# Gram/edge phase tail and batch-norm set-up of the next phase: accumulation closing, weight splitting, and order of the first group's work

A Trainium2 kernel in raw Bass, reviewed for correctness before it was run.

## The reference

~~~python
import numpy as np
import jax
import jax.numpy as jnp
def _softmax(x, axis=-1):
    return jax.nn.softmax(x, axis=axis)
def _gelu(x):
    return jax.nn.gelu(x, approximate=True)
def _silu(x):
    return jax.nn.silu(x)
def _sigmoid(x):
    return jax.nn.sigmoid(x)
def _layernorm(x, axis=-1, eps=1e-05):
    m = jnp.mean(x, axis=axis, keepdims=True)
    v = jnp.var(x, axis=axis, keepdims=True)
    return (x - m) / jnp.sqrt(v + eps)
def _scatter_add(tgt, idx, src, axis=0):
    return tgt.at[idx].add(src)
def _segment_sum(src, seg, n):
    return jax.ops.segment_sum(src, seg, n)
kernel_name = 'mk_gnn_preln_d2_gnn_r64_19785d'
def setup_inputs(seed: int=0):
    np.random.seed(seed)
    _w = jnp.asarray
    def _rec_inputs():
        import jax
        import jax.numpy as jnp
        _gk = jax.random.key(seed)
        x = -0.0002117 + 1 * jax.random.normal(jax.random.fold_in(_gk, 1), (50000, 256), jnp.float32)
        src = jax.random.randint(jax.random.fold_in(_gk, 2), (12500,), 0, 50000, jnp.int32)
        dst = jnp.minimum((50000 * jax.random.uniform(jax.random.fold_in(_gk, 3), (12500,)) ** 2.0).astype(jnp.int32), 49999)
        _o = jnp.argsort(dst, stable=True)
        src = src[_o]
        dst = dst[_o]
        edge_attr_256 = -5.16925e-05 + 1.00005 * jax.random.normal(jax.random.fold_in(_gk, 13), (12500, 256), jnp.float32)
        return (x, src, dst, edge_attr_256)
    x, src, dst, edge_attr_256 = _rec_inputs()
    def _L0_gnn_setup():
        import jax, jax.numpy as jnp
        import numpy as np
        N_NODES = 100000
        N_EDGES = 6250
        C = 256
        NUM_GRAPHS = 64
        EPS = 1e-05
        key = jax.random.key(seed)
        ks = jax.random.split(key, 12)
        x = jax.random.normal(ks[0], (N_NODES, C), dtype=jnp.float32)
        edge_index = jax.random.randint(ks[1], (2, N_EDGES), 0, N_NODES, dtype=jnp.int32)
        edge_attr = jax.random.normal(ks[2], (N_EDGES, C), dtype=jnp.float32)
        batch = jnp.sort(jax.random.randint(ks[3], (N_NODES,), 0, NUM_GRAPHS, dtype=jnp.int32))
        s1 = 1.0 / np.sqrt(C)
        s2 = 1.0 / np.sqrt(2 * C)
        W1 = jax.random.normal(ks[4], (C, 2 * C), dtype=jnp.float32) * s1
        b1 = jnp.zeros((2 * C,), dtype=jnp.float32)
        bn_gamma = jnp.ones((2 * C,), dtype=jnp.float32)
        bn_beta = jnp.zeros((2 * C,), dtype=jnp.float32)
        W2 = jax.random.normal(ks[5], (2 * C, C), dtype=jnp.float32) * s2
        b2 = jnp.zeros((C,), dtype=jnp.float32)
        ln_w = jnp.ones((C,), dtype=jnp.float32)
        ln_b = jnp.zeros((C,), dtype=jnp.float32)
        gn_w = jnp.ones((C,), dtype=jnp.float32)
        gn_b = jnp.zeros((C,), dtype=jnp.float32)
        gn_ms = jnp.ones((C,), dtype=jnp.float32)
        return dict(x=x, edge_index=edge_index, edge_attr=edge_attr, batch=batch, W1=W1, b1=b1, bn_gamma=bn_gamma, bn_beta=bn_beta, W2=W2, b2=b2, ln_w=ln_w, ln_b=ln_b, gn_w=gn_w, gn_b=gn_b, gn_ms=gn_ms)
    _L0_gnn_all = _L0_gnn_setup()
    _L0_gnn_in = {k: v for k, v in _L0_gnn_all.items() if k in ('W1', 'b1', 'bn_gamma', 'bn_beta', 'W2', 'b2', 'ln_w', 'ln_b', 'gn_w', 'gn_b', 'gn_ms')}
    del _L0_gnn_all
    def _L1_gnn_setup():
        import jax, jax.numpy as jnp
        import numpy as np
        N_NODES = 10000
        N_EDGES = 5000
        D = 256
        key = jax.random.key(seed)
        k_x, k_w, k_m, k_s, k_d = jax.random.split(key, 5)
        x = jax.random.normal(k_x, (N_NODES, D), dtype=jnp.float32)
        W = jax.random.normal(k_w, (D, D), dtype=jnp.float32)
        M = jax.random.normal(k_m, (D, D), dtype=jnp.float32)
        edge_src = jax.random.randint(k_s, (N_EDGES,), 0, N_NODES, dtype=jnp.int64)
        edge_dst = jax.random.randint(k_d, (N_EDGES,), 0, N_NODES, dtype=jnp.int64)
        return {'x': x, 'W': W, 'M': M, 'edge_src': edge_src, 'edge_dst': edge_dst}
    _L1_gnn_all = _L1_gnn_setup()
    _L1_gnn_in = {k: v for k, v in _L1_gnn_all.items() if k in ('W', 'M')}
    del _L1_gnn_all
    return {'x': x, 'src': src, 'dst': dst, 'edge_attr_256': edge_attr_256, 'L0_gnn_W1': _L0_gnn_in['W1'], 'L0_gnn_b1': _L0_gnn_in['b1'], 'L0_gnn_bn_gamma': _L0_gnn_in['bn_gamma'], 'L0_gnn_bn_beta': _L0_gnn_in['bn_beta'], 'L0_gnn_W2': _L0_gnn_in['W2'], 'L0_gnn_b2': _L0_gnn_in['b2'], 'L0_gnn_ln_w': _L0_gnn_in['ln_w'], 'L0_gnn_ln_b': _L0_gnn_in['ln_b'], 'L0_gnn_gn_w': _L0_gnn_in['gn_w'], 'L0_gnn_gn_b': _L0_gnn_in['gn_b'], 'L0_gnn_gn_ms': _L0_gnn_in['gn_ms'], 'L1_gnn_W': _L1_gnn_in['W'], 'L1_gnn_M': _L1_gnn_in['M']}
def reference(x, src, dst, edge_attr_256, L0_gnn_W1, L0_gnn_b1, L0_gnn_bn_gamma, L0_gnn_bn_beta, L0_gnn_W2, L0_gnn_b2, L0_gnn_ln_w, L0_gnn_ln_b, L0_gnn_gn_w, L0_gnn_gn_b, L0_gnn_gn_ms, L1_gnn_W, L1_gnn_M):
    import jax
    import jax.numpy as jnp
    def _L0_gnn_ref(x, edge_index, edge_attr, batch, W1, b1, bn_gamma, bn_beta, W2, b2, ln_w, ln_b, gn_w, gn_b, gn_ms):
        import jax, jax.numpy as jnp
        import numpy as np
        N_NODES = 100000
        N_EDGES = 6250
        C = 256
        NUM_GRAPHS = 64
        EPS = 1e-05
        src, dst = (edge_index[0], edge_index[1])
        msg = jax.nn.relu(x[src] + edge_attr)
        agg = jnp.zeros_like(x).at[dst].add(msg)
        h = x + agg
        h = h @ W1 + b1
        mu = jnp.mean(h, axis=0)
        var = jnp.mean((h - mu) ** 2, axis=0)
        h = (h - mu) / jnp.sqrt(var + EPS) * bn_gamma + bn_beta
        h = jax.nn.relu(h) @ W2 + b2
        cnt = jax.ops.segment_sum(jnp.ones((h.shape[0],), h.dtype), batch, NUM_GRAPHS)
        denom = jnp.maximum(cnt, 1.0) * C
        mean_g = jax.ops.segment_sum(h.sum(axis=1), batch, NUM_GRAPHS) / denom
        h = h - mean_g[batch][:, None]
        var_g = jax.ops.segment_sum((h * h).sum(axis=1), batch, NUM_GRAPHS) / denom
        h = h * jax.lax.rsqrt(var_g + EPS)[batch][:, None] * ln_w + ln_b
        cnt_c = jnp.maximum(cnt, 1.0)[:, None]
        mean = jax.ops.segment_sum(h, batch, NUM_GRAPHS) / cnt_c
        out = h - mean[batch] * gn_ms
        var2 = jax.ops.segment_sum(out * out, batch, NUM_GRAPHS) / cnt_c
        out = out * jax.lax.rsqrt(var2 + EPS)[batch] * gn_w + gn_b
        out = jax.nn.relu(out)
        return x + out
    def _L1_gnn_ref(x, W, M, edge_src, edge_dst):
        import jax, jax.numpy as jnp
        import numpy as np
        N_NODES = 10000
        N_EDGES = 5000
        D = 256
        self_term = x @ W
        msg = x @ M
        agg = jax.ops.segment_sum(msg[edge_src], edge_dst, num_segments=x.shape[0])
        return jax.nn.relu(self_term + agg)
    edge_index = jnp.stack([src, dst])
    batch0 = jnp.zeros((50000,), jnp.int32)
    h = jnp.maximum(_layernorm(x, axis=-1), 0.0)
    x = x + _L0_gnn_ref(h, edge_index, edge_attr_256, batch0, L0_gnn_W1, L0_gnn_b1, L0_gnn_bn_gamma, L0_gnn_bn_beta, L0_gnn_W2, L0_gnn_b2, L0_gnn_ln_w, L0_gnn_ln_b, L0_gnn_gn_w, L0_gnn_gn_b, L0_gnn_gn_ms)
    h = jnp.maximum(_layernorm(x, axis=-1), 0.0)
    x = x + _L1_gnn_ref(h, L1_gnn_W, L1_gnn_M, src, dst)
    return x
_drawn_inputs = setup_inputs
def setup_inputs(seed=0):
    import zlib
    import numpy as np
    out = dict(_drawn_inputs(seed))
    spreads = {'L0_gnn_b1': (0.0, 2.0),
     'L0_gnn_bn_gamma': (1.0, 0.2),
     'L0_gnn_bn_beta': (0.0, 0.276),
     'L0_gnn_b2': (0.0, 0.573),
     'L0_gnn_ln_w': (1.0, 0.6),
     'L0_gnn_ln_b': (0.0, 0.767),
     'L0_gnn_gn_w': (1.0, 0.2),
     'L0_gnn_gn_b': (0.0, 0.1),
     'L0_gnn_gn_ms': (1.0, 0.2)}
    factors = {}
    for name, (base, spread) in spreads.items():
        noise = np.random.default_rng([zlib.crc32(name.encode()), seed]).standard_normal(out[name].shape)
        drawn = base * np.exp(spread * noise) if base else spread * noise
        out[name] = jnp.asarray(drawn.astype(out[name].dtype))
    for name, factor in factors.items():
        out[name] = (out[name] * factor).astype(out[name].dtype)
    return out
~~~

## The kernel before

This version passed the check below.

Parts that the change does not touch are left out, as marked.

~~~python
import concourse.bass as bass
from concourse import mybir
from contextlib import ExitStack
import math
FP32 = mybir.dt.float32
FP32R = mybir.dt.float32r
I32 = mybir.dt.int32
ALU = mybir.AluOpType
ACT = mybir.ActivationFunctionType
NODES, CH, HID, EDGES = 50000, 256, 512, 12500
P = 128
T = 4
GC = P * T
WHOLE = NODES // GC
NG = WHOLE + 1
LAST = (NODES - WHOLE * GC) // T
COLS = NG * T
UW, RU = 24, 8
KC = CH // P
HC = HID // P
EP = P - 1
ET = -(-EDGES // EP)
EREST = EDGES - EP * (ET - 1)
ST = -(-EDGES // P)
SREST = EDGES - P * (ST - 1)
NO_ROW = 1 << 20
EPS = 1e-5
CA = CH + 16
# ... lines 29 to 31 left out
def ring(at, size):
    k, u, r, n = at
    assert n % size == 0
    return u % size, r * (n // size) + u // size
def is_int(k):
    return isinstance(k, int)
def inside(at, n):
# ... lines 39 to 67 left out
GU, EU = 6, 6
EH = EU // 2
AHEAD = 9
# ... lines 71 to 90 left out
def gnn_kernel(nc, x, src, dst, edge_attr, W1, b1, bn_gamma, bn_beta, W2, b2, ln_w, ln_b,
               gn_w, gn_b, gn_ms, W, M, out):
    sum_table = nc.dram_tensor("sum_table", (ET * P, CH), FP32, kind="Internal").ap()
    id_table = nc.dram_tensor("id_table", (P * COLS, 1), I32, kind="Internal").ap()
    dst_table = nc.dram_tensor("dst_table", (ET * P,), I32, kind="Internal").ap()
    sorted_src = nc.dram_tensor("sorted_src", (ST * P, 1), I32, kind="Internal").ap()
    sorted_dst = nc.dram_tensor("sorted_dst", (ST * P, 1), I32, kind="Internal").ap()
    sorted_attr = nc.dram_tensor("sorted_attr", (ST * P, CH), FP32, kind="Internal").ap()
    xy_table = nc.dram_tensor("xy_table", (NG, P, 2, T * CH), FP32, kind="Internal").ap()
    x1_table = nc.dram_tensor("x1_table", (NODES, CH), FP32, kind="Internal").ap()
    x1d_table = nc.dram_tensor("x1d_table", (ET * P, CH), FP32, kind="Internal").ap()
    with ExitStack() as ctx:
        def sb(name, shape, dt=FP32, scope=ctx, side="left"):
            size = 4 * math.prod(shape[1:])
            return scope.enter_context(nc.sbuf_tensor(name, shape, dt, side=side, align_bytes=512 if size >= 512 else 64))
        weights = ctx.enter_context(ExitStack())
        phase = []
        def sem(name):
            phase.append(nc.alloc_semaphore(name))
# ... lines 110 to 114 left out
        bank = [ctx.enter_context(nc.psum_tensor(f"bank{i}", [P, 512], FP32)) for i in range(2)]
        pair = [ctx.enter_context(nc.psum_tensor(f"pair{i}", [P, 2, 512], FP32)) for i in range(3)]
# ... lines 117 to 150 left out
        SC = 8
        CW = ST * P // SC
# ... lines 153 to 203 left out
        eadd_done = sem("eadd_done")
        msg_done = sem("msg_done")
        tot_made = sem("tot_made")
        tot_kept = sem("tot_kept")
        carried = sem("carried")
        q_done = sem("q_done")
        corr_done = sem("corr_done")
        ones_made = sem("ones_made")
        index_made = sem("index_made")
        spots_made = sem("spots_made")
        spot_parts = sem("spot_parts")
        split_loaded = sem("split_loaded")
        split_done = sem("split_done")
        G, B = bank[0], (bank[1], pair[2][:, 1, :])
        tot_ps = pair[0][:, 0, 0:CH]
        GH = 3
        with ExitStack() as scope, nc.Block() as block:
            zeros = sb("zeros", [P, 512], scope=scope)
            vec_rows = sb("vec_rows", [24, P], scope=scope)
            dst_f = sb("dst_f", [P, ET], scope=scope)
            last_of = sb("last_of", [P, ET], scope=scope)
            once_last = sb("once_last", [P, ET], scope=scope)
            carry_key = sb("carry_key", [P, ET], scope=scope)
            edge_id = sb("edge_id", [P, ET], I32, scope=scope)
            no_rows = sb("no_rows", [P, COLS], I32, scope=scope)
# ... lines 229 to 275 left out
            def _(sp):
# ... lines 277 to 284 left out
                def edge(at):
# ... lines 286 to 298 left out
                    if inside(at, ET):
                        t = at[0]
                        s, _ = ring(at, EU)
                        sp.wait_ge(tot_kept, t + 1)
                        sp.dma_start(sum_table[bass.ds(t * P, P), :], e_tot[:, s, 0:CH]).then_inc(sum_out[s], 16)
                group((0, 0, 0, GU))
                sp.wait_ge(pads, 1)
# ... lines 306 to 327 left out
                for k in range(4, GU):
                    group((k, k, 0, GU))
                sp.dma_start(W1s[:], W1.rearrange("(k p) n -> p k n", p=P)).then_inc(split_loaded, 16)
                sp.dma_start(W2s[:], W2.rearrange("(k p) n -> p k n", p=P)).then_inc(split_loaded, 16)
                sp.wait_ge(dst_out, 16)
                sp.wait_ge(index_made, 1)
                for k in range(GU, AHEAD):
                    group((k, k % GU, k // GU, GU))
# ... lines 336 to 343 left out
            def _(pool):
# ... lines 345 to 348 left out
                def edge(t):
# ... lines 350 to 352 left out
                    pool.indirect_dma_start(e_s[:, s, :], None, x[:, :],
                                            bass.IndirectOffsetOnAxis(ap=index[:, t, 0:1], axis=0),
                                            bounds_check=NODES - 1, oob_is_err=False).then_inc(sd_in[s], 16)
                    pool.indirect_dma_start(e_d[:, s, :], None, x[:, :],
                                            bass.IndirectOffsetOnAxis(ap=index[:, t, 1:2], axis=0),
                                            bounds_check=NODES - 1, oob_is_err=False).then_inc(sd_in[s], 16)
                    if t == 0:
                        pool.wait_ge(ids_clear, 16)
                        pool.wait_ge(spots_made, 1)
                    pool.indirect_dma_start(id_table[:, :],
                                            bass.IndirectOffsetOnAxis(ap=spot[:, t:t + 1], axis=0),
                                            index[:, t, 3:4], None,
                                            bounds_check=P * COLS - 1, oob_is_err=False).then_inc(id_out[s], 16)
                pool.memset(ident[:], 0.0).then_inc(ident_zero, 1)
                pool.wait_ge(ident_zero, 1)
                pool.affine_select(out=ident[:], in_=ident[:], compare_op=ALU.not_equal, fill=1.0, base=0,
# ... lines 369 to 371 left out
                with pool.If(pool.value_load(unsorted[0:1, 0:1], min_val=0, max_val=1) > 0):
# ... lines 373 to 376 left out
                    for j, table in enumerate((src, dst)):
                        pool.dma_start(edge_pairs[:, 0:ST - 1, j], table[0:full].rearrange("(t p) -> p t", p=P),
                                       allow_slow_non_contiguous=True).then_inc(keys_loaded, 16)
                        pool.dma_start(edge_pairs[0:SREST, ST - 1, j:j + 1],
                                       table[full:EDGES].rearrange("(p a) -> p a", a=1),
                                       allow_slow_non_contiguous=True).then_inc(keys_loaded, 16)
                    for c in range(SC):
                        if c > 0:
# ... lines 385 to 389 left out
                    def move(t, n):
# ... lines 391 to 401 left out
                        pool.indirect_dma_start(sorted_attr[:, :], where, attr_tile[:], None,
                                                bounds_check=ST * P - 1, oob_is_err=False).then_inc(attr_out, 16)
                        for j, table in enumerate((sorted_src, sorted_dst)):
                            pool.indirect_dma_start(table[:, :], where, pair_tile[:, j:j + 1], None,
# ... lines 406 to 412 left out
                    pool.wait_ge(pairs_out, 32 * ST)
                pool.wait_ge(index_made, 1)
                for t in range(ET):
                    edge(t)
# ... lines 417 to 421 left out
            def _(act):
# ... lines 423 to 453 left out
                def edge(at):
# ... lines 455 to 457 left out
                    if inside(five, ET):
# ... lines 459 to 463 left out
                        after(act, sum_out[s], 16 * used)
                        act.activation(e_tot[:, s, 0:CH], tot_ps, ACT.Copy).then_inc(tot_kept, 1)
                        carry(back(five, -1), False)
                    one = back(at, 1)
# ... lines 468 to 489 left out
                for v, n in ((b1, 4), (bn_gamma, 4), (bn_beta, 4), (b2, 2), (ln_w, 2), (ln_b, 2),
                             (gn_w, 2), (gn_b, 2), (gn_ms, 2)):
                    act.dma_start(vec_rows[row:row + n, :], v.rearrange("(t p) -> t p", p=P)).then_inc(vec_loaded, 16)
                    row += n
                act.dma_start(Ws[:], W.rearrange("(k p) n -> p k n", p=P)).then_inc(loaded, 16)
# ... lines 495 to 497 left out
            def _(dve):
# ... lines 499 to 601 left out
                dve.memset(eps[:], EPS)
                dve.memset(zeros[:], 0.0).then_inc(consts, 1)
                group((0, 0, 0, GU))
                dve.wait_ge(ones_made, 1)
# ... lines 606 to 610 left out
                dve.wait_ge(falls_turned, 1)
                dve.reduce_max(any_fall[:], pair[1][0:1, 1, 0:ET], axis=mybir.AxisListType.X).then_inc(falls_made, 1)
                dve.wait_ge(falls_made, 3)
                dve.tensor_copy(unsorted[:], any_fall[:]).then_inc(flag_made, 1)
# ... lines 615 to 659 left out
                dve.memset(prev_last[:, 0:1], -1.0)
                dve.tensor_copy(prev_last[:, 1:ET], pair[1][:, 1, 0:ET - 1]).then_inc(idx_chain, 1)
                dve.wait_ge(idx_chain, 1)
                dve.tensor_copy(index[:, :, 0], src_f[:])
# ... lines 664 to 682 left out
                dve.scalar_tensor_tensor(out=once_last[:], in0=last_of[:], scalar=0.5, in1=real_edge[:],
                                         op0=ALU.mult, op1=ALU.mult).then_inc(index_made, 1)
                dve.wait_ge(index_made, 1)
                node = index[:, :, 2]
                dve.tensor_scalar(parts[:, 0, :], node, 2, P - 1, ALU.logical_shift_right, ALU.bitwise_and)
                dve.tensor_scalar(parts[:, 1, :], node, 9, 2, ALU.logical_shift_right, ALU.logical_shift_left)
                dve.tensor_scalar(parts[:, 2, :], node, T - 1, None, ALU.bitwise_and)
                dve.tensor_scalar(parts[:, 3, :], node, 16, 16, ALU.logical_shift_right,
                                  ALU.logical_shift_left).then_inc(spot_parts, 1)
                dve.wait_ge(spot_parts, 1)
                dve.scalar_tensor_tensor(out=parts[:, 0, :], in0=parts[:, 0, :], scalar=float(COLS),
                                         in1=parts[:, 1, :], op0=ALU.mult, op1=ALU.add)
                dve.tensor_tensor(parts[:, 2, :], parts[:, 2, :], parts[:, 3, :], ALU.add).then_inc(spot_parts, 1)
                dve.wait_ge(spot_parts, 2)
                dve.tensor_tensor(spot[:], parts[:, 0, :], parts[:, 2, :], ALU.add).then_inc(spots_made, 1)
                for k in range(2, GU):
                    group((k, k, 0, GU))
                dve.wait_ge(split_loaded, 32)
                dve.tensor_copy(W1h[:], W1s[:])
                dve.tensor_copy(W2h[:], W2s[:]).then_inc(split_done, 1)
                dve.wait_ge(split_done, 1)
                dve.tensor_tensor(W1l[:], W1s[:], W1h[:].bitcast(FP32), ALU.subtract)
                dve.tensor_tensor(W2l[:], W2s[:], W2h[:].bitcast(FP32), ALU.subtract)
                dve.wait_ge(index_made, 1)
                for k in range(GU, AHEAD):
                    group((k, k % GU, k // GU, GU))
                mixed_rounds(dve, group, edge, 2, 6)
                dve.wait_ge(vec_turned, 1)
                dve.tensor_copy(vec[:], pair[2][:, 0, 0:24])
            @block.tensor
            def _(pe):
                pe.wait_ge(consts, 1)
                pe.matmul(G[:, :], zeros[:, 0:P], zeros[:, 0:512], start=True, stop=False, skip_group_check=True)
                for b in B:
                    pe.matmul(b[:, :], zeros[:, 0:P], zeros[:, 0:512], start=True, stop=False, skip_group_check=True)
                pe.wait_ge(ones_made, 1)
                def add(o, a, b):
                    return pe.matmul(o, a, b, start=False, stop=False, skip_group_check=True)
                def group(at):
                    at = back(at, 3)
                    if not inside(at, NG):
                        return
                    k = at[0]
                    s, _ = ring(at, GH)
                    p, n = group_shape(k)
                    pe.wait_ge(h_done, k + 1)
                    for j in range(n):
                        h = hr[0:p, s, j, 0:CH + 1]
                        add(G[:, 0:CH + 1], h[:, 0:P], h)
                        last = add(G[:, CH + 1:CH + 2 + P], h[:, P:CH], h[:, P:CH + 1])
                    last.then_inc(gram_done, 1)
                def edge(at):
                    seven = back(at, 7)
                    if inside(seven, ET):
                        t = seven[0]
                        s, _ = ring(seven, EU)
                        pe.wait_ge(q_done, t + 1)
                        q = e_q[:, s, 0:CH + 1]
                        add(B[0][:, 0:CH + 1], e_tot[:, s, 0:P], q)
                        add(B[1][:, 0:CH + 1], e_tot[:, s, P:CH], q).then_inc(corr_done, 1)
                    four = back(at, 4)
                    if inside(four, ET):
                        t = four[0]
                        s, _ = ring(four, EU)
                        pe.wait_ge(carried, t + 1)
                        pe.matmul(tot_ps, e_sel[:, s, :], e_hs[:, s, :], start=True,
                                  stop=True).then_inc(tot_made, 1)
                pe.wait_ge(ident_made, 1)
                pe.wait_ge(falls_made, 2)
                pe.transpose(pair[1][0:1, 1, 0:ET], falls[:, P:P + 1], ident[0:ET, 0:ET]).then_inc(falls_turned, 1)
                pe.wait_ge(falls_made, 3)
                pe.wait_ge(rows_float, 1)
                for j in range(3):
                    pe.transpose(pair[1][:, 0, j * P:j * P + ET], rows_f[:, j, :], ident[0:ET, 0:ET])
                pe.matmul(pair[1][:, 1, 0:ET], rows_f[:, 1, P - 1:P].broadcast_to([ET, P]), ident[0:ET, 0:ET],
                          start=True, stop=True).then_inc(turned, 1)
                for k in range(AHEAD):
                    group((k, k % GU, k // GU, GU))
                mixed_rounds(pe, group, edge, 3, 7)
                pe.wait_ge(vec_loaded, 16 * 9)
                pe.transpose(pair[2][:, 0, 0:24], vec_rows[:], ident[0:24, 0:24]).then_inc(vec_turned, 1)
                pe.matmul(G[:, :], zeros[:, 0:P], zeros[:, 0:512], start=False, stop=True, skip_group_check=True)
                for b in B:
                    pe.matmul(b[:, :], zeros[:, 0:P], zeros[:, 0:512], start=False, stop=True, skip_group_check=True)
        def turn_over(pe, target, times):
            for _ in range(times):
                pe.matmul(target, ident[:], Ws[:].rearrange("p a b -> p (a b)"), start=True, stop=True)
        next_phase()
        c0 = sem("c0")
        d_copied = sem("d_copied")
        d_made = sem("d_made")
        t_made = sem("t_made")
        wt_made = sem("wt_made")
        q_made = sem("q_made")
        var_made = sem("var_made")
        sdev_made = sem("sdev_made")
        N = float(NODES)
        bn_ready = sem("bn_ready")
        NU = 4
        AU = 2
        KEPT = 2 * NU
        MOST = NG - 7
        NPEEL = KEPT // NU + 2
        kept = ctx.enter_context(ExitStack())
        xy_kept = sb("xy_kept", [P, KEPT, 2, T * CH], scope=kept)
        def stays(k):
            return is_int(k) and k < KEPT
        x2_in = [sem(f"x2_in{s}") for s in range(NU)]
        a2_in = [sem(f"a2_in{s}") for s in range(AU)]
        y_out = [sem(f"y_out{s}") for s in range(AU)]
        xh_out = [sem(f"xh_out{s}") for s in range(NU)]
        blank_made = sem("blank_made")
        slots_clear = sem("slots_clear")
        a2_clear = sem("a2_clear")
# ... lines 797 to 810 left out
        with ExitStack() as scope, nc.Block() as block:
# ... lines 812 to 818 left out
            WT = r32[:].rearrange("p a b -> p (a b)")[:, 2 * CH:2 * CH + KC * HID].rearrange(
# ... lines 820 to 830 left out
            def _(sp):
                def step(at):
# ... lines 833 to 855 left out
                    if inside(at, ET):
                        if is_int(at[0]) and at[0] == 0:
                            sp.wait_ge(blank_made, 1)
                        sp.dma_start(x1d_table[bass.ds(at[0] * P, P), :], blank[:]).then_inc(slots_clear, 16)
                rounds(sp, step, WHOLE - 2, NU, NPEEL, NG - WHOLE + 2 + 6)
                sp.wait_ge(slots_clear, 16 * ET)
                for s in range(AU):
                    sp.wait_ge(y_out[s], 16 * (-(-(NG - s) // AU) - KEPT // AU))
                for s in range(NU):
                    sp.wait_ge(xh_out[s], 16 * (-(-(NG - s) // NU) - KEPT // NU))
            @block.gpsimd
            def _(pool):
                def step(at):
                    if inside(at, NG):
                        k = at[0]
                        s, _ = ring(at, AU)
                        p, n = group_shape(k)
                        after(pool, t2_made, k - AU + 1)
                        pool.nop(nofuse=True)
                        pool.memset(ar[0:p, s, 0:n, :], 0.0)
                        pool.tensor_copy(idx[0:p, s, 0:n], ids[0:p, bass.ds(k * T, n)]).then_inc(a2_clear, 1)
                        pool.wait_ge(a2_clear, k + 1)
                        pool.nop(nofuse=True)
                        if is_int(k) and k == 1:
                            pool.memset(blank[:], 0.0).then_inc(blank_made, 1)
                        for j in range(n):
                            pool.indirect_dma_start(ar[0:p, s, j, :], None, sum_table[:, :],
                                                    bass.IndirectOffsetOnAxis(ap=idx[0:p, s, j:j + 1], axis=0),
                                                    bounds_check=ET * P - 1, oob_is_err=False
                                                    ).then_inc(a2_in[s], 16)
                    two = back(at, 2)
                    if inside(two, NG):
                        k = two[0]
                        s, _ = ring(two, NU)
                        h, _ = ring(two, AU)
                        p, n = group_shape(k)
                        pool.wait_ge(h2n_done, k + 1)
                        pool.nop(nofuse=True)
                        pool.tensor_tensor(xbuf(k, s)[0:p, 0:n, :], xbuf(k, s)[0:p, 0:n, :], hr[0:p, h, 0:n, :],
                                           ALU.add).then_inc(xh2_done, 1)
                rounds(pool, step, WHOLE - 2, NU, NPEEL, NG - WHOLE + 2 + 2)
            @block.scalar
            def _(act):
                def norm(at):
                    if not inside(at, NG):
                        return []
                    k = at[0]
                    s, used = ring(at, NU)
                    h, _ = ring(at, AU)
                    p, n = group_shape(k)
                    def piece(j):
                        if j == 0:
                            act.wait_ge(x2_in[s], 16 * (used + 1))
# ... lines 909 to 916 left out
                def hidden(at, m):
# ... lines 918 to 921 left out
                    after(act, rl_kept, (k - 1) * HC + m + 1)
                    act.wait_ge(z_made, k * HC + m + 1)
                    act.activation(r32[:, m, 0:n], z_ps[m][:, 0:n], ACT.Relu, bias=bnC[:, m:m + 1],
                                   scale=bnA[:, m:m + 1]).then_inc(r_kept, 1)
                def keep_y(at):
# ... lines 927 to 938 left out
                    last.then_inc(y_kept, 1)
                def keep_high(at):
                    if not inside(at, NG):
                        return
# ... lines 943 to 945 left out
                    act.wait_ge(t2_made, k + 1)
                    after(act, z_made, (k - 1) * HC)
                    for c in range(KC):
                        last = act.activation(tH[:, s, c, 0:n], hT_ps[:, c, 0:n], ACT.Copy)
                    last.then_inc(th_kept, 1)
                def step(at):
                    keep_y(back(at, 2))
                    keep_high(back(at, -1))
                    pieces = norm(back(at, -2))
                    for m in range(HC):
                        hidden(at, m)
                        for piece in (pieces[0:2], pieces[2:4], [], [])[m]:
                            piece()
                for c in range(KC):
                    act.activation(Dm[:, c * CH:(c + 1) * CH], B[c][:, 0:CH], ACT.Copy, scale=1.0 / N)
                    act.activation(sums[:, 2 + c:3 + c], B[c][:, CH:CH + 1], ACT.Copy, scale=1.0 / N)
                act.activation(sums[:, 0:1], G[:, CH:CH + 1], ACT.Copy, scale=1.0 / N)
                act.activation(sums[:, 1:2], G[:, CH + 1 + P:CH + 2 + P], ACT.Copy,
                               scale=1.0 / N).then_inc(d_copied, 1)
                for k in range(2):
                    for piece in norm((k, k, 0, NU)):
                        piece()
                act.wait_ge(var_made, 1)
                act.activation(small[:, 4, :], small[:, 3, :], ACT.Sqrt, bias=eps[:]).then_inc(sdev_made, 1)
                keep_high((0, 0, 0, NU))
                act.wait_ge(bn_ready, 1)
                rounds(act, step, WHOLE - 2, NU, NPEEL, NG - WHOLE + 2 + 2)
            @block.vector
            def _(dve):
                def add(at):
                    if not inside(at, NG):
                        return
                    k = at[0]
                    s, used = ring(at, AU)
                    p, n = group_shape(k)
                    dve.wait_ge(h2n_done, k + 1)
                    dve.wait_ge(a2_in[s], 16 * T * used + 16 * n)
                    dve.tensor_tensor(ar[0:p, s, 0:n, :], ar[0:p, s, 0:n, :], hr[0:p, s, 0:n, :],
                                      ALU.add).then_inc(h2_done, 1)
                def keep_low(at):
                    if not inside(at, NG):
                        return
# ... lines 988 to 991 left out
                    for c in range(KC):
                        last = dve.tensor_tensor(tL[:, s, c, 0:n], hT_ps[:, c, 0:n],
                                                 tH[:, s, c, 0:n].bitcast(FP32), ALU.subtract)
                    last.then_inc(tl_kept, 1)
                def stats(at, c):
# ... lines 997 to 1012 left out
                def high(at, m):
# ... lines 1014 to 1017 left out
                    s, _ = ring(at, 2)
                    dve.wait_ge(r_kept, k * HC + m + 1)
                    after(dve, y_made, k - 1)
                    dve.tensor_copy(rH[:, s, m, 0:n], r32[:, m, 0:n]).then_inc(rh_kept, 1)
                def low(at, m):
# ... lines 1023 to 1026 left out
                    s, _ = ring(at, 2)
                    dve.wait_ge(rh_kept, k * HC + m + 1)
                    dve.tensor_tensor(rL[:, s, m, 0:n], r32[:, m, 0:n], rH[:, s, m, 0:n].bitcast(FP32),
                                      ALU.subtract).then_inc(rl_kept, 1)
                def step(at):
                    stats(back(at, 2), 0)
                    keep_low(back(at, -1))
                    stats(back(at, 2), 1)
                    high(at, 0)
# ... lines 1036 to 1045 left out
                def link(ins):
                    count[0] += 1
                    ins.then_inc(c0, 1)
                    dve.wait_ge(c0, count[0])
                dve.wait_ge(d_copied, 1)
                for o, g, f in ((0, 0, 1.0), (P, P, 2.0), (3 * P, CH + 1, 1.0)):
                    dve.scalar_tensor_tensor(out=Dm[:, o:o + P], in0=G[:, g:g + P], scalar=f / N,
                                             in1=Dm[:, o:o + P], op0=ALU.mult, op1=ALU.add)
                for j in range(2):
                    last = dve.scalar_tensor_tensor(out=mh[:, j:j + 1], in0=sums[:, 2 + j:3 + j], scalar=1.0,
                                                    in1=sums[:, j:j + 1], op0=ALU.mult, op1=ALU.add)
                last.then_inc(d_made, 1)
                dve.wait_ge(t_made, 1)
                for j in range(KC):
                    last = dve.tensor_tensor(WT[:, j, :], W1s[:, j, :], pair[0][:, j, :], ALU.mult)
                last.then_inc(wt_made, 1)
                dve.wait_ge(q_made, 1)
                link(dve.tensor_copy(small[:, 0:2, :], pair[1][:, 0, 0:8].rearrange("p (a b) -> p a b", a=2)))
                zq, zm = small[:, 0, :], small[:, 1, :]
                link(dve.tensor_tensor(small[:, 2, :], zm, zm, ALU.mult))
                link(dve.tensor_tensor(small[:, 2, :], zq, small[:, 2, :], ALU.subtract))
                dve.tensor_scalar(small[:, 3, :], small[:, 2, :], 0.0, None, ALU.max).then_inc(var_made, 1)
                link(dve.tensor_tensor(small[:, 5, :], zm, b1v, ALU.add))
                link(dve.tensor_tensor(small[:, 5, :], b1v, small[:, 5, :], ALU.subtract))
                dve.wait_ge(sdev_made, 1)
                link(dve.reciprocal(small[:, 6, :], small[:, 4, :]))
                link(dve.tensor_tensor(bnA[:], small[:, 6, :], gammav, ALU.mult))
                link(dve.tensor_tensor(small[:, 7, :], bnA[:], small[:, 5, :], ALU.mult))
                dve.tensor_tensor(bnC[:], small[:, 7, :], betav, ALU.add).then_inc(bn_ready, 1)
                add((0, 0, 0, NU))
                add((1, 1, 0, NU))
                keep_low((0, 0, 0, NU))
                rounds(dve, step, WHOLE - 2, NU, NPEEL, NG - WHOLE + 2 + 2)
            @block.tensor
            def _(pe):
                def turn(at):
                    if not inside(at, NG):
                        return
                    k = at[0]
                    s, _ = ring(at, AU)
                    p, n = group_shape(k)
                    pe.wait_ge(h2_done, k + 1)
                    after(pe, tl_kept, k)
                    for c in range(KC):
                        for j in range(n):
                            last = pe.transpose(hT_ps[:, c, j * p:j * p + p],
                                                ar[0:p, s, j, c * P:(c + 1) * P], ident[0:p, 0:p])
                    last.then_inc(t2_made, 1)
                def hidden(at, m):
# ... lines 1095 to 1099 left out
                    if m == 0:
                        pe.wait_ge(tl_kept, k + 1)
                    after(pe, r_kept, (k - 1) * HC + m + 1)
                    parts = [(w, t, c) for w, t in ((W1h, tH), (W1l, tH), (W1h, tL)) for c in range(KC)]
                    for i, (w, t, c) in enumerate(parts):
# ... lines 1105 to 1107 left out
                def output(at, m):
# ... lines 1109 to 1113 left out
                    if m == 0:
                        after(pe, y_kept, k)
                    pe.wait_ge(rl_kept, k * HC + m + 1)
                    for c in range(KC):
                        for i, (w, t) in enumerate(((W2h, rH), (W2l, rH), (W2h, rL))):
                            last = pe.matmul(y_ps[c][:, 0:n], w[:, m, c * P:(c + 1) * P], t[:, s, m, 0:n],
                                             start=m == 0 and i == 0, stop=m == HC - 1 and i == 2)
                    if m == HC - 1:
                        last.then_inc(y_made, 1)
                def step(at):
                    turn(back(at, -1))
                    for m in range(HC):
                        hidden(at, m)
                        output(back(at, 1), m)
                pe.wait_ge(d_made, 1)
                for o in range(KC):
                    for l in range(KC):
                        last = pe.matmul(pair[0][:, o, :], Dm[:, l * CH + o * P:l * CH + o * P + P],
                                         W1s[:, l, :], start=l == 0, stop=l == KC - 1)
                last.then_inc(t_made, 1)
                pe.wait_ge(wt_made, 1)
                for m in range(HC):
                    for l in range(KC):
                        pe.matmul(pair[1][:, 0, m:m + 1], WT[:, l, m * P:m * P + P], ones[:],
                                  start=l == 0, stop=l == KC - 1)
                for m in range(HC):
                    for l in range(KC):
                        last = pe.matmul(pair[1][:, 0, 4 + m:5 + m], W1s[:, l, m * P:m * P + P], mh[:, l:l + 1],
                                         start=l == 0, stop=l == KC - 1)
                last.then_inc(q_made, 1)
                turn((0, 0, 0, NU))
                pe.wait_ge(var_made, 1)
                rounds(pe, step, WHOLE - 2, NU, 1, NG - WHOLE + 2 + 1)
        weights.close()
        next_phase()
        c1 = sem("c1")
        mu_in = sem("mu_in")
        mu_made = sem("mu_made")
        vg_in = sem("vg_in")
        vg_made = sem("vg_made")
        v1_made = sem("v1_made")
        s1_made = sem("s1_made")
        v2_made = sem("v2_made")
        s2_made = sem("s2_made")
        gn_ready = sem("gn_ready")
        mu, vg = pair[0][:, 0, 0:1], pair[0][:, 1, 0:1]
        row = [small[:, i, 0:2] for i in range(16)]
        RL = 12
        OL = 4
        LEAD = 10
        ALL = NG
# ... lines 1165 to 1185 left out
        EARLY = 8
# ... lines 1187 to 1192 left out
        with ExitStack() as scope, nc.Block() as block:
# ... lines 1194 to 1256 left out
            def _(pool):
# ... lines 1258 to 1266 left out
                def step(at):
# ... lines 1268 to 1280 left out
                    for j in range(n):
                        pool.indirect_dma_start(x1d_table[:, :],
                                                bass.IndirectOffsetOnAxis(ap=slot[0:p, part, s * T + j:s * T + j + 1], axis=0),
                                                x1r[0:p, s, j, :], None, bounds_check=ET * P - 1,
                                                oob_is_err=False).then_inc(xd_out[s], 16)
                set_slots(0, 0)
                rounds(pool, step, NG, UW, ALL, 0)
# ... lines 1288 to 1290 left out
                for t in range(EARLY):
                    pool.indirect_dma_start(early_rows(t), None, x1_table[:, :],
                                            bass.IndirectOffsetOnAxis(ap=index[:, t, 0:1], axis=0),
                                            bounds_check=NODES - 1, oob_is_err=False).then_inc(early_in, 16)
                pool.wait_ge(early_in, 16 * EARLY)
            @block.scalar
# ... lines 1297 to 1348 left out
            def _(dve):
                def step(at):
                    one = back(at, 1)
                    if inside(one, NG):
# ... lines 1353 to 1363 left out
                        dve.tensor_tensor(flat(x1r[:, b, :, :], p, n), flat(xh, p, n),
                                          flat(pair[0][:, :, :], p, n), ALU.add).then_inc(x1_done, 1)
                    four = back(at, 4)
                    if inside(four, NG):
# ... lines 1368 to 1419 left out
                E, V = ymv[:, :, 0], ymv[:, :, 1]
# ... lines 1421 to 1513 left out
        XU = 28
        LATE = 13
        XH = 7
# ... lines 1517 to 1533 left out
        with ExitStack() as scope, nc.Block() as block:
# ... lines 1535 to 1578 left out
            def _(pool):
                def gather(t):
# ... lines 1581 to 1583 left out
                    pool.indirect_dma_start(source_rows(s), None, x1_table[:, :],
                                            bass.IndirectOffsetOnAxis(ap=index[:, t, 0:1], axis=0),
                                            bounds_check=NODES - 1, oob_is_err=False).then_inc(s4_in[s], 16)
                def scatter(t):
                    s = t % XU
                    pool.wait_ge(o4_done, t + 1)
                    pool.nop(nofuse=True)
                    pool.indirect_dma_start(out[:, :], bass.IndirectOffsetOnAxis(ap=index[:, t, 2:3], axis=0),
                                            e_o[:, s, :], None, bounds_check=NODES - 1,
                                            oob_is_err=False).then_inc(o4_out[s], 16)
                for t in range(ET + LATE):
                    if EARLY <= t < ET:
# ... lines 1596 to 1729 left out
_INS = ['x', 'src', 'dst', 'edge_attr_256', 'L0_gnn_W1', 'L0_gnn_b1', 'L0_gnn_bn_gamma', 'L0_gnn_bn_beta',
        'L0_gnn_W2', 'L0_gnn_b2', 'L0_gnn_ln_w', 'L0_gnn_ln_b', 'L0_gnn_gn_w', 'L0_gnn_gn_b', 'L0_gnn_gn_ms',
        'L1_gnn_W', 'L1_gnn_M']
def kernel(**inputs):
# ... lines 1734 to 1739 left out
    for name in _INS:
        a = _np.ascontiguousarray(inputs[name])
        arrays[f"in_{name}"] = a
        args.append(nc.dram_tensor(f"in_{name}", a.shape, _mybir.dt.from_np(a.dtype), kind="ExternalInput").ap())
    out = nc.dram_tensor("out", (NODES, CH), _mybir.dt.float32, kind="ExternalOutput").ap()
# ... lines 1745 to 1748 left out
~~~

## The change

The change shortens the hand-over between the Gram/edge phase and the main MLP phase. The closing matmuls on the edge banks become `stop` flags on the last edge's own matmuls, and the vector transpose runs when the last node group is done instead of after all edges. The high/low weight splits move into the next phase, where VectorE would otherwise wait for TensorE. There the first group's add, transpose and high/low copies are overlapped with the batch-norm statistics, whose small results move from `pair[1]` to `bank[0]`.

~~~diff
--- before.py
+++ after.py
@@ -212,9 +212,8 @@
         index_made = sem("index_made")
         spots_made = sem("spots_made")
         spot_parts = sem("spot_parts")
         split_loaded = sem("split_loaded")
-        split_done = sem("split_done")
         G, B = bank[0], (bank[1], pair[2][:, 1, :])
         tot_ps = pair[0][:, 0, 0:CH]
         GH = 3
         with ExitStack() as scope, nc.Block() as block:
@@ -696,18 +695,12 @@
                 dve.wait_ge(spot_parts, 2)
                 dve.tensor_tensor(spot[:], parts[:, 0, :], parts[:, 2, :], ALU.add).then_inc(spots_made, 1)
                 for k in range(2, GU):
                     group((k, k, 0, GU))
-                dve.wait_ge(split_loaded, 32)
-                dve.tensor_copy(W1h[:], W1s[:])
-                dve.tensor_copy(W2h[:], W2s[:]).then_inc(split_done, 1)
-                dve.wait_ge(split_done, 1)
-                dve.tensor_tensor(W1l[:], W1s[:], W1h[:].bitcast(FP32), ALU.subtract)
-                dve.tensor_tensor(W2l[:], W2s[:], W2h[:].bitcast(FP32), ALU.subtract)
-                dve.wait_ge(index_made, 1)
                 for k in range(GU, AHEAD):
                     group((k, k % GU, k // GU, GU))
                 mixed_rounds(dve, group, edge, 2, 6)
+                dve.wait_ge(split_loaded, 32)
                 dve.wait_ge(vec_turned, 1)
                 dve.tensor_copy(vec[:], pair[2][:, 0, 0:24])
             @block.tensor
             def _(pe):
@@ -715,10 +708,10 @@
                 pe.matmul(G[:, :], zeros[:, 0:P], zeros[:, 0:512], start=True, stop=False, skip_group_check=True)
                 for b in B:
                     pe.matmul(b[:, :], zeros[:, 0:P], zeros[:, 0:512], start=True, stop=False, skip_group_check=True)
                 pe.wait_ge(ones_made, 1)
-                def add(o, a, b):
-                    return pe.matmul(o, a, b, start=False, stop=False, skip_group_check=True)
+                def add(o, a, b, end=False):
+                    return pe.matmul(o, a, b, start=False, stop=end, skip_group_check=True)
                 def group(at):
                     at = back(at, 3)
                     if not inside(at, NG):
                         return
@@ -730,17 +723,22 @@
                         h = hr[0:p, s, j, 0:CH + 1]
                         add(G[:, 0:CH + 1], h[:, 0:P], h)
                         last = add(G[:, CH + 1:CH + 2 + P], h[:, P:CH], h[:, P:CH + 1])
                     last.then_inc(gram_done, 1)
+                    if is_int(k) and k == NG - 1:
+                        pe.matmul(G[:, :], zeros[:, 0:P], zeros[:, 0:512], start=False, stop=True, skip_group_check=True)
+                        pe.wait_ge(vec_loaded, 16 * 9)
+                        pe.transpose(pair[2][:, 0, 0:24], vec_rows[:], ident[0:24, 0:24]).then_inc(vec_turned, 1)
                 def edge(at):
                     seven = back(at, 7)
                     if inside(seven, ET):
                         t = seven[0]
                         s, _ = ring(seven, EU)
                         pe.wait_ge(q_done, t + 1)
                         q = e_q[:, s, 0:CH + 1]
-                        add(B[0][:, 0:CH + 1], e_tot[:, s, 0:P], q)
-                        add(B[1][:, 0:CH + 1], e_tot[:, s, P:CH], q).then_inc(corr_done, 1)
+                        end = is_int(t) and t == ET - 1
+                        add(B[0][:, 0:CH + 1], e_tot[:, s, 0:P], q, end)
+                        add(B[1][:, 0:CH + 1], e_tot[:, s, P:CH], q, end).then_inc(corr_done, 1)
                     four = back(at, 4)
                     if inside(four, ET):
                         t = four[0]
                         s, _ = ring(four, EU)
@@ -758,13 +756,8 @@
                           start=True, stop=True).then_inc(turned, 1)
                 for k in range(AHEAD):
                     group((k, k % GU, k // GU, GU))
                 mixed_rounds(pe, group, edge, 3, 7)
-                pe.wait_ge(vec_loaded, 16 * 9)
-                pe.transpose(pair[2][:, 0, 0:24], vec_rows[:], ident[0:24, 0:24]).then_inc(vec_turned, 1)
-                pe.matmul(G[:, :], zeros[:, 0:P], zeros[:, 0:512], start=False, stop=True, skip_group_check=True)
-                for b in B:
-                    pe.matmul(b[:, :], zeros[:, 0:P], zeros[:, 0:512], start=False, stop=True, skip_group_check=True)
         def turn_over(pe, target, times):
             for _ in range(times):
                 pe.matmul(target, ident[:], Ws[:].rearrange("p a b -> p (a b)"), start=True, stop=True)
         next_phase()
@@ -777,8 +770,9 @@
         var_made = sem("var_made")
         sdev_made = sem("sdev_made")
         N = float(NODES)
         bn_ready = sem("bn_ready")
+        high_made = sem("high_made")
         NU = 4
         AU = 2
         KEPT = 2 * NU
         MOST = NG - 7
@@ -875,10 +869,8 @@
                         pool.memset(ar[0:p, s, 0:n, :], 0.0)
                         pool.tensor_copy(idx[0:p, s, 0:n], ids[0:p, bass.ds(k * T, n)]).then_inc(a2_clear, 1)
                         pool.wait_ge(a2_clear, k + 1)
                         pool.nop(nofuse=True)
-                        if is_int(k) and k == 1:
-                            pool.memset(blank[:], 0.0).then_inc(blank_made, 1)
                         for j in range(n):
                             pool.indirect_dma_start(ar[0:p, s, j, :], None, sum_table[:, :],
                                                     bass.IndirectOffsetOnAxis(ap=idx[0:p, s, j:j + 1], axis=0),
                                                     bounds_check=ET * P - 1, oob_is_err=False
@@ -892,8 +884,9 @@
                         pool.wait_ge(h2n_done, k + 1)
                         pool.nop(nofuse=True)
                         pool.tensor_tensor(xbuf(k, s)[0:p, 0:n, :], xbuf(k, s)[0:p, 0:n, :], hr[0:p, h, 0:n, :],
                                            ALU.add).then_inc(xh2_done, 1)
+                pool.memset(blank[:], 0.0).then_inc(blank_made, 1)
                 rounds(pool, step, WHOLE - 2, NU, NPEEL, NG - WHOLE + 2 + 2)
             @block.scalar
             def _(act):
                 def norm(at):
@@ -964,11 +957,11 @@
                                scale=1.0 / N).then_inc(d_copied, 1)
                 for k in range(2):
                     for piece in norm((k, k, 0, NU)):
                         piece()
+                keep_high((0, 0, 0, NU))
                 act.wait_ge(var_made, 1)
                 act.activation(small[:, 4, :], small[:, 3, :], ACT.Sqrt, bias=eps[:]).then_inc(sdev_made, 1)
-                keep_high((0, 0, 0, NU))
                 act.wait_ge(bn_ready, 1)
                 rounds(act, step, WHOLE - 2, NU, NPEEL, NG - WHOLE + 2 + 2)
             @block.vector
             def _(dve):
@@ -1054,14 +1047,22 @@
                 for j in range(2):
                     last = dve.scalar_tensor_tensor(out=mh[:, j:j + 1], in0=sums[:, 2 + j:3 + j], scalar=1.0,
                                                     in1=sums[:, j:j + 1], op0=ALU.mult, op1=ALU.add)
                 last.then_inc(d_made, 1)
+                dve.tensor_copy(W1h[:], W1s[:]).then_inc(high_made, 1)
+                dve.wait_ge(high_made, 1)
+                dve.tensor_tensor(W1l[:], W1s[:], W1h[:].bitcast(FP32), ALU.subtract)
                 dve.wait_ge(t_made, 1)
                 for j in range(KC):
                     last = dve.tensor_tensor(WT[:, j, :], W1s[:, j, :], pair[0][:, j, :], ALU.mult)
                 last.then_inc(wt_made, 1)
+                add((0, 0, 0, NU))
+                dve.tensor_copy(W2h[:], W2s[:]).then_inc(high_made, 1)
+                dve.wait_ge(high_made, 2)
+                dve.tensor_tensor(W2l[:], W2s[:], W2h[:].bitcast(FP32), ALU.subtract)
+                keep_low((0, 0, 0, NU))
                 dve.wait_ge(q_made, 1)
-                link(dve.tensor_copy(small[:, 0:2, :], pair[1][:, 0, 0:8].rearrange("p (a b) -> p a b", a=2)))
+                link(dve.tensor_copy(small[:, 0:2, :], bank[0][:, 0:8].rearrange("p (a b) -> p a b", a=2)))
                 zq, zm = small[:, 0, :], small[:, 1, :]
                 link(dve.tensor_tensor(small[:, 2, :], zm, zm, ALU.mult))
                 link(dve.tensor_tensor(small[:, 2, :], zq, small[:, 2, :], ALU.subtract))
                 dve.tensor_scalar(small[:, 3, :], small[:, 2, :], 0.0, None, ALU.max).then_inc(var_made, 1)
@@ -1071,11 +1072,9 @@
                 link(dve.reciprocal(small[:, 6, :], small[:, 4, :]))
                 link(dve.tensor_tensor(bnA[:], small[:, 6, :], gammav, ALU.mult))
                 link(dve.tensor_tensor(small[:, 7, :], bnA[:], small[:, 5, :], ALU.mult))
                 dve.tensor_tensor(bnC[:], small[:, 7, :], betav, ALU.add).then_inc(bn_ready, 1)
-                add((0, 0, 0, NU))
                 add((1, 1, 0, NU))
-                keep_low((0, 0, 0, NU))
                 rounds(dve, step, WHOLE - 2, NU, NPEEL, NG - WHOLE + 2 + 2)
             @block.tensor
             def _(pe):
                 def turn(at):
@@ -1130,20 +1129,19 @@
                     for l in range(KC):
                         last = pe.matmul(pair[0][:, o, :], Dm[:, l * CH + o * P:l * CH + o * P + P],
                                          W1s[:, l, :], start=l == 0, stop=l == KC - 1)
                 last.then_inc(t_made, 1)
+                for m in range(HC):
+                    for l in range(KC):
+                        pe.matmul(bank[0][:, 4 + m:5 + m], W1s[:, l, m * P:m * P + P], mh[:, l:l + 1],
+                                  start=l == 0, stop=l == KC - 1)
+                turn((0, 0, 0, NU))
                 pe.wait_ge(wt_made, 1)
                 for m in range(HC):
                     for l in range(KC):
-                        pe.matmul(pair[1][:, 0, m:m + 1], WT[:, l, m * P:m * P + P], ones[:],
-                                  start=l == 0, stop=l == KC - 1)
-                for m in range(HC):
-                    for l in range(KC):
-                        last = pe.matmul(pair[1][:, 0, 4 + m:5 + m], W1s[:, l, m * P:m * P + P], mh[:, l:l + 1],
+                        last = pe.matmul(bank[0][:, m:m + 1], WT[:, l, m * P:m * P + P], ones[:],
                                          start=l == 0, stop=l == KC - 1)
                 last.then_inc(q_made, 1)
-                turn((0, 0, 0, NU))
-                pe.wait_ge(var_made, 1)
                 rounds(pe, step, WHOLE - 2, NU, 1, NG - WHOLE + 2 + 1)
         weights.close()
         next_phase()
         c1 = sem("c1")
~~~

## The check

The check is the build for the chip, then a run in the instruction-level simulator with its race detector on. The run must end, and the outputs must be finite and agree with the reference within bounds. The ways it can end:

A. it passes
B. a data race: two accesses to the same memory (SBUF, PSUM or DRAM) that nothing orders, a PSUM bank conflict among them
C. a semaphore race: a wait that different increments can meet, or an increment or clear that is not ordered with a wait and can change what the wait sees
D. deadlock or hang: instructions wait on each other for ever, whether the build finds the cycle, the simulator stops, or the run times out
E. NaN or inf turns up in an output or on the way
F. wrong values: finite, but they differ from the reference by more than the check allows
G. a read of memory that was never written or still holds another tile's data, or an access out of bounds
H. the build refuses the kernel: no space, an operand or instruction that the hardware rules do not allow, or a check of the builder such as low-precision accumulation
I. the chip stops the program with an error

## The review, before the run

**New wait order in the MLP phase (deadlock).**
- VectorE runs `d_made`, W1 split, wait `t_made`, `wt_made`, `add(0)`, W2 split, `keep_low(0)`, wait `q_made`.
- TensorE runs wait `d_made`, `t_made`, the four `mh` columns, `turn(0)` (needs `h2_done` 1), wait `wt_made`, `q_made`.
- ScalarE runs `d_copied`, `norm` 0 and 1, `keep_high(0)` (needs `t2_made` 1), wait `var_made`.
- The chain is `t_made` → `wt_made` → `h2_done` → `t2_made` → `th_kept` → `tl_kept` → `q_made` wait → `var_made` → `sdev_made` → `bn_ready`. Each link needs only earlier ones. `add(0)` also needs `h2n_done` 1 and `a2_in[0]` 64, from work that ScalarE and GpSimd start on their own. No cycle appears.

**`bank[0]` reuse.**
- It held G. ScalarE's reads end at `d_copied`. VectorE waits for that, finishes its own G reads, and raises `d_made`. TensorE waits for `d_made` before writing columns 4 to 7.
- Columns 4 to 7 are written first and 0 to 3 later. Each column is an unbroken start/stop pair, so clearing the bank's bits leaves finished data intact. The Trainium skill's "PSUM — Partial Sum Buffer" page says `first_mm` clears bits, not data.
- VectorE reads `bank[0][:, 0:8]` after `q_made`.
- The removed `pe.wait_ge(var_made, 1)` is covered. The first `step` starts with `turn(1)`, which needs `h2_done` 2, and `add((1, 1, 0, NU))` follows that read on VectorE. No later z matmul can overwrite the columns early.

**`hT_ps`.** `turn(0)` now runs before the q matmuls. If `hT_ps` is `pair[1]`, nothing else in the set-up uses that pair any more. If it is `pair[0]`, `h2_done` comes after VectorE's WT reads of `pair[0]`. Both are ordered.

**Split weights.**
- `high_made` goes 1 then 2, with waits for 1 and 2, all on VectorE.
- TensorE's first `hidden` waits for `tl_kept` 1, raised after W1l and W2l in VectorE order. `output` waits for `rl_kept`, later still.
- W1s and W2s are loaded before the phase boundary, because `dve.wait_ge(split_loaded, 32)` remains and matches two DMAs of 16.
- W1s was already read in the second phase. W2s was not, so its allocation must outlive the first block; that line is not shown.

**WT and r32.** WT aliases columns 512 to 1535 of `r32`. In `hidden`, ScalarE writes `r32` only after `z_made`, and TensorE issues those matmuls after reading WT.

**End of the Gram phase.**
- NG is 98 and the last group has 84 partitions, so it should reach `group` as a Python integer and `k == NG - 1` should fire once. The last edge, 98 of 99, holds 54 edges and should be peeled too.
- B's last matmuls, which now carry `stop`, write columns 0:257, exactly the columns read later. The opening matmul covered all 512 with `skip_group_check=True`. The data is right either way.
- G keeps its full-width closing matmul, after its last add.
- The transpose writes `pair[2][:, 0, :]`, a different bank from `B[1]`, so VectorE's copy to `vec` may overlap the last edge adds.

**The `vec_loaded` wait.** It now sits inside the mixed rounds. If ScalarE issued those nine loads after its own rounds, TensorE would stop, `tot_made` would stall, and ScalarE would never reach them. The visible order (loads, `Ws` load, then three unseen lines before VectorE's function) suggests that the rounds follow the loads.

**`blank`.** The memset moves to the head of GpSimd's stream. SP still waits for `blank_made` 1, and there is one increment. It is safe unless `blank` shares bytes with W2s, and nothing shown says so.

**Smaller points.** The dropped second `index_made` wait repeated an earlier one. `keep_high(0)` before the square root needs nothing from `var_made`. The arithmetic is unchanged.

The place that deserves the least trust is the pair of assumptions outside the shown code: W2s surviving into the second phase, and the vector loads being issued before ScalarE's rounds.

Chances: A 0.66, B 0.06, C 0.02, D 0.10, E 0.02, F 0.04, G 0.05, H 0.04, I 0.01.

Forecast: A

## The result

The version passed the check. It also gave the right result on a Trainium2 chip.

## Which parts matter

Each of these was run through the same check:

- the change without its part at lines 216 to 706 (from `split_done = sem("split_done")`) of the kernel before: passed the check

## Why

The riskiest part is the new order of waits around group 0, and it closes.

- **TensorE:** after the `mh` columns it runs `turn((0, 0, 0, NU))`, which needs `h2_done` 1.
- **VectorE:** it gives that in `add((0, 0, 0, NU))`, after raising `wt_made`. It then reaches `keep_low((0, 0, 0, NU))`, which needs ScalarE's high copy, and only later raises `var_made`.
- **ScalarE:** `keep_high((0, 0, 0, NU))` now stands before `act.wait_ge(var_made, 1)`. It needs only `t2_made` 1; its `z_made` bound is negative for `k = 0`.

The small slip here would have been to leave `keep_high` behind the `var_made` wait. ScalarE would then wait there, ahead of `keep_high` in its order. VectorE would wait in `keep_low`, ahead of the instruction that raises `var_made`. Neither could move. That variant was not run.

**`bank[0]`.** ScalarE's reads of G end with `d_copied`. VectorE waits for that, reads G itself and raises `d_made`, and TensorE writes columns 4 to 7 only after `pe.wait_ge(d_made, 1)`. VectorE reads the eight columns after `q_made`.

The dropped `pe.wait_ge(var_made, 1)` was already implied in the old order: `turn((0, 0, 0, NU))` stood ahead of it and needed `h2_done` 1 from an `add` that followed the read of the small results. In the new order neither `h2_done` 1 nor `tl_kept` 1 gives that, since `add(0)` and `keep_low(0)` now come before the read of `bank[0]`. What holds TensorE is the first `turn(back(at, -1))`, which needs `h2_done` 2. That comes from `add((1, 1, 0, NU))`, which VectorE runs after the read. Had that add moved up beside the first one, this order would be gone. It would matter if the z outputs (`z_ps`, whose definition is left out) use `bank[0]`.

Columns 0 to 7 are eight separate accumulation groups in one bank. Each finishes its two matmuls before the next starts, so a later `start` clears only status bits. Interleaving the `l` trips across columns would have lost partial sums.

**Split weights.** `high_made` reaches 1 and then 2, and each subtraction waits for the copy it reads. W1l and W2l precede `keep_low(0)` on VectorE, and TensorE's first `hidden` waits for `tl_kept` 1. Both source loads are covered by `dve.wait_ge(split_loaded, 32)`, two increments of 16, before the first block ends.

The run that kept the old split in the first phase, beside the new one in the second, also passed. So taking it out is neither what makes the version correct nor a cover for another fault. The full version's pass shows that W2s still held its values in the second block.

**End of the first phase.** NG is 98, and ET is 99 with 54 edges in the last tile. The branch `if is_int(k) and k == NG - 1:` must run for `vec_turned` to rise; VectorE waits for it, so a trip held only as a loop register would have hung the run. The run ended, so the branch fired. The vector loads were therefore also not held up behind TensorE's wait on `vec_loaded`.

The transpose goes to `pair[2][:, 0, 0:24]`, while `B[1]` is `pair[2][:, 1, :]`. VectorE may copy `vec` beside the last edge adds without sharing a bank.

**`blank`.** There is still one `blank_made` increment, now earlier, and SP still waits for it.

The evidence does not settle whether the `stop` flags on the last edge are needed. It also does not give the bank behind `hT_ps`, or show how much time was saved. No other part was left out in a run of its own.

## On a chip

The check's race detector counts two engines meeting unordered in one PSUM bank as a data race, a meeting which the Trainium skill's "PSUM — Partial Sum Buffer" page says the hardware does not arbitrate. Here the version also gave the right result on a Trainium2 chip, and the code keeps the overlapping engines in different banks at the `vec` copy.

## The review in hindsight

The forecast was right. The deciding step was writing out the chain `t_made` → `wt_made` → `h2_done` → `t2_made` → `th_kept` → `tl_kept` → `q_made` wait → `var_made`, and seeing that each link needs only earlier ones.

The second good step was noticing that the removed `var_made` wait on TensorE is covered by "`turn(1)`, which needs `h2_done` 2", whose `add` follows the read.

The two assumptions it marked as least certain, W2s living into the second block and the vector loads coming before ScalarE's rounds, rested on left-out lines. The run bore both out.

One point left unsaid: it rightly noted that `keep_high(0)` before the square root "needs nothing from `var_made`", and its chain uses that order, but it did not say that the move is required, because VectorE's `keep_low(0)` now precedes the raise of `var_made`.

## What to carry to other kernels

When work is moved ahead of a wait on one engine, follow every engine that feeds it and check that its producer has moved ahead of the matching wait too. When a wait is deleted, name the remaining wait that still orders the same two accesses and recheck it against the new program order. Where small results share a PSUM bank and each accumulation group begins with its own `first_mm` matmul, finish each group before starting the next, since a `first_mm` matmul clears the status bits of the whole bank in the quadrants it writes. In a peeled loop, confirm that a branch guarded by a Python-integer test falls in a peeled trip whenever another engine waits on what it raises.
